# A change to a kernel

A Trainium2 kernel in Tile for eight cores. Each change is traced through the code before it is run; then its result is given, and at the end why.

## The inputs

From the reference program:

~~~python
kernel_name = 'mk_flamingo_gated_d1_seqx_r4_60c537'
~~~

The reference program's inputs, by name, type and shape, before any split over the cores:

~~~text
x: bfloat16 [4, 512, 256]
ctx_512: bfloat16 [4, 512, 128]
g_xattn: bfloat16 [1]
g_ffn: bfloat16 [1]
L0_xattn_Wk: bfloat16 [256, 256]
L0_xattn_bk: bfloat16 [256]
L0_xattn_Wq: bfloat16 [256, 256]
L0_xattn_bq: bfloat16 [256]
L0_xattn_Wv: bfloat16 [256, 256]
L0_xattn_bv: bfloat16 [256]
L0_xattn_Wck: bfloat16 [128, 256]
L0_xattn_bck: bfloat16 [256]
L0_xattn_Wcq: bfloat16 [256, 256]
L0_xattn_bcq: bfloat16 [256]
L0_xattn_Wcv: bfloat16 [128, 256]
L0_xattn_bcv: bfloat16 [256]
L0_xattn_Wp: bfloat16 [256, 256]
L0_xattn_bp: bfloat16 [256]
L0_ffn_Wg: bfloat16 [256, 8]
L0_ffn_Ws1: bfloat16 [256, 512]
L0_ffn_Ws3: bfloat16 [256, 512]
L0_ffn_Ws2: bfloat16 [512, 256]
L0_ffn_We1: bfloat16 [8, 256, 512]
L0_ffn_We3: bfloat16 [8, 256, 512]
L0_ffn_We2: bfloat16 [8, 512, 256]
~~~

## The kernel

This version passes the check below.

~~~python
from contextlib import ExitStack
import concourse.bass as bass
import concourse.tile as tile
from concourse import dve_ops, mybir
from concourse.expressions import RuntimeValue
from concourse.libnrt import ArmIdentity, TRN2_NUM_CORES_PER_NODE, get_dma_mask_from_physical
from concourse.masks import make_identity
BF = mybir.dt.bfloat16
HF = mybir.dt.float16
F32 = mybir.dt.float32
I32 = mybir.dt.int32
AF = mybir.ActivationFunctionType
OP = mybir.AluOpType
AX = mybir.AxisListType
ds = bass.ds
EPS = 1e-5
def input_shard_spec():
    return {
        "x": (("core_a", "core_b"), None, None),
        "ctx_512": (("core_a", "core_b"), None, None),
    }
def kernel(tc, ins, outs):
    nc = tc.nc
    x, ctx = ins["x"][:], ins["ctx_512"][:]
    out = outs[0][:]
    pid = nc.partition_id()
    par = pid % 2
    W = {k.replace("L0_xattn_", "").replace("L0_ffn_", ""): v[:] for k, v in ins.items()}
    with (
        tc.sbuf_pool(name="const", bufs=1) as cp,
        tc.sbuf_pool(name="work", bufs=1) as wp,
        tc.sbuf_pool(name="rot", bufs=3) as rp,
    ):
        def ctile(shape, dt, name):
            return cp.tile(shape, dt, name=name)
        stack = ExitStack()
        stack.enter_context(tc.manual_schedule())
        ppool = ExitStack()
        pp = ppool.enter_context(tc.psum_pool(name="ps", bufs=1))
        def big(shape, dt, name):
            return pp.tile(shape, dt, name=name, tag="big", bufs=3)
        xs = ctile([128, 4, 256], BF, "xs")
        xv = x[0].rearrange("(j p) d -> p j d", p=128)
        cs = ctile([128, 4, 128], BF, "cs")
        nc.sync.dma_start(out=xs[:, 0:2], in_=xv[:, 0:2])
        nc.scalar.dma_start(out=xs[:, 2:4], in_=xv[:, 2:4])
        nc.sync.dma_start(out=cs[:], in_=ctx[0].rearrange("(j p) d -> p j d", p=128))
        def loadw(name, kt, n, eng):
            t = ctile([128, kt, n], BF, "w" + name)
            eng.dma_start(out=t[:], in_=W[name].rearrange("(k p) n -> p k n", p=128))
            return t
        wck = loadw("Wck", 1, 256, nc.scalar)
        wcv = loadw("Wcv", 1, 256, nc.scalar)
        wcq = loadw("Wcq", 2, 256, nc.sync)
        wq = loadw("Wq", 2, 256, nc.sync)
        wk = loadw("Wk", 2, 256, nc.sync)
        wv = loadw("Wv", 2, 256, nc.sync)
        xo = ctile([128, 2, 256], BF, "xo")
        nc.sync.dma_start(out=xo[:], in_=x[0].rearrange("(q p t) d -> t p q d", q=2, t=2)[ds(par, 1)].rearrange("t p q d -> (t p) q d"))
        wpj = loadw("Wp", 2, 256, nc.sync)
        wg = loadw("Wg", 2, 8, nc.sync)
        w1, w3, w2 = [None] * 9, [None] * 9, [None] * 9
        for e in range(9):
            if e == 0:
                s1, s3, s2 = W["Ws1"], W["Ws3"], W["Ws2"]
            else:
                s1, s3, s2 = W["We1"][e - 1], W["We3"][e - 1], W["We2"][e - 1]
            w1[e] = ctile([128, 2, 512], BF, f"w1_{e}")
            w3[e] = ctile([128, 2, 512], BF, f"w3_{e}")
            w2[e] = ctile([128, 4, 256], BF, f"w2_{e}")
            nc.sync.dma_start(out=w1[e][:], in_=s1.rearrange("(k p) n -> p k n", p=128))
            nc.sync.dma_start(out=w3[e][:], in_=s3.rearrange("(k p) n -> p k n", p=128))
            nc.sync.dma_start(out=w2[e][:], in_=s2.rearrange("(k p) n -> p k n", p=128))
        wz = ctile([128, 512], HF, "wz")
        nc.vector.memset(wz[:], 0.0)
        epst = ctile([128, 1], F32, "epst")
        nc.vector.memset(epst[:], EPS)
        dume = ctile([128, 1], F32, "dume")
        nc.scalar.activation(dume[:], epst[:], AF.Exp)
        mhalf = ctile([128, 4], F32, "mhalf")
        nc.vector.memset(mhalf[:], -0.5)
        ones_row = ctile([1, 256], HF, "ones_row")
        nc.vector.memset(ones_row[:], 1.0)
        identb = ctile([128, 128], BF, "identb")
        ident = ctile([128, 128], HF, "ident")
        for t in (identb, ident):
            nc.gpsimd.memset(t[:], 0.0)
            nc.gpsimd.affine_select(out=t[:], in_=t[:], compare_op=OP.not_equal, fill=1.0, base=0, pattern=[[-1, 128]], channel_multiplier=1)
        pm_i = ctile([128, 2], I32, "pm_i")
        nc.gpsimd.iota(pm_i[:], pattern=[[0, 2]], base=0, channel_multiplier=1)
        qcol = ctile([128, 2, 2], BF, "qcol")
        for i, n in enumerate(["bcq", "bq"]):
            nc.gpsimd.dma_start(out=qcol[:, i], in_=W[n].rearrange("(m p) -> p m", p=128), allow_slow_non_contiguous=True)
        va = wp.tile([128, 4, 16, 17], HF, name="va")
        vca = wp.tile([128, 4, 16, 17], HF, name="vca")
        nc.gpsimd.memset(vca[:, :, :, 16:17], 1.0)
        nc.gpsimd.memset(va[:, :, :, 16:17], 1.0)
        warm = pp.tile([128, 512], F32, name="warm", tag="acc1")
        def keep_warm(n):
            for _ in range(n):
                nc.tensor.matmul(warm[:], wz[:, 0:128], wz[:], start=True, stop=True)
        keep_warm(8)
        def ln_stats(src, n, tagp, tiles=False, wp=wp):
            st = wp.tile([128, n, 6], F32, name=tagp + "st")
            mv = wp.tile([128, n, 2], F32, name=tagp + "mv")
            ve = wp.tile([128, n], F32, name=tagp + "ve")
            rs = wp.tile([128, n], F32, name=tagp + "rs")
            for j in range(n):
                nc.vector.bn_stats(st[:, j], src[j] if tiles else src[:, j])
            for j in range(n):
                nc.vector.bn_aggr(mv[:, j], st[:, j])
            nc.vector.tensor_scalar(ve[:], mv[:, :, 1], EPS, None, op0=OP.add)
            nc.gpsimd.tensor_tensor(rs[:], ve[:], mhalf[:, 0:n], op=OP.pow)
            return mv, rs
        def ln_apply(dst, src, j, mv, rs, eng):
            eng.tensor_scalar(dst[:, j], src[:, j], mv[:, j, 0:1], rs[:, j:j + 1], op0=OP.subtract, op1=OP.mult)
        xn = wp.tile([128, 4, 256], HF, name="xn")
        xnT = wp.tile([128, 2, 4, 128], HF, name="xnT")
        cT = wp.tile([128, 4, 128], BF, name="cT")
        kT = wp.tile([128, 2, 512], HF, name="kT")
        kcT = wp.tile([128, 2, 512], HF, name="kcT")
        qm = wp.tile([128, 2, 2, 256], HF, name="qm")
        qcm = wp.tile([128, 2, 2, 256], HF, name="qcm")
        tpc = big([128, 4, 128], BF, "tpc")
        for j in range(4):
            nc.tensor.transpose(tpc[:, j], cs[:, j], identb[:])
        keep_warm(2)
        nc.scalar.copy(cT[:], tpc[:])
        pkc = big([128, 2, 512], F32, "pkc")
        for m in range(2):
            nc.tensor.matmul(pkc[:, m], wck[:, 0, 128 * m:128 * m + 128], cT[:].rearrange("p j t -> p (j t)"), start=True, stop=True)
        pmb = ctile([128, 2], I32, "pmb")
        nc.vector.tensor_scalar(pmb[:], pm_i[:], 4, 1, op0=OP.logical_shift_right, op1=OP.bitwise_and)
        pm = ctile([128, 2], F32, "pm")
        nc.vector.tensor_scalar(pm[:, 0:1], pmb[:, 0:1], 0.0, None, op0=OP.is_equal)
        nc.vector.tensor_scalar(pm[:, 1:2], pmb[:, 1:2], 1.0, None, op0=OP.is_equal)
        mv1, rs1 = ln_stats(xs, 4, "a")
        tri = ctile([128, 128], BF, "tri")
        nc.gpsimd.memset(tri[:], 1.0)
        nc.gpsimd.affine_select(out=tri[:], in_=tri[:], compare_op=OP.is_ge, fill=0.0, base=0, pattern=[[1, 128]], channel_multiplier=-1)
        mask = tri[:].rearrange("k (q t) -> k t q", t=2)[:, ds(par, 1), :]
        podd = {kb: [wp.tile([128, 2, 2, 256], BF, name=f"pod{kb}{i}") for i in range(2)] for kb in (1, 3)}
        for kb in (1, 3):
            for i in range(2):
                nc.gpsimd.memset(podd[kb][i][:, :, :, 64 * kb - 64:64 * kb], 0.0)
        ustr = ctile([128, 128], HF, "ustr")
        nc.gpsimd.memset(ustr[:], 1.0)
        nc.gpsimd.affine_select(out=ustr[:], in_=ustr[:], compare_op=OP.is_gt, fill=0.0, base=0, pattern=[[1, 128]], channel_multiplier=-1)
        ones_sq = ctile([128, 128], HF, "ones_sq")
        nc.gpsimd.memset(ones_sq[:], 1.0)
        iotaf = ctile([128, 513], HF, "iotaf")
        nc.gpsimd.iota(iotaf[:], pattern=[[1, 513]], base=0, channel_multiplier=0, allow_small_or_imprecise_dtypes=True)
        iota8 = ctile([128, 8], F32, "iota8")
        nc.gpsimd.iota(iota8[:], pattern=[[1, 8]], base=0, channel_multiplier=0, allow_small_or_imprecise_dtypes=True)
        ones8 = ctile([128, 8], F32, "ones8")
        nc.gpsimd.memset(ones8[:], 1.0)
        gcol = ctile([128, 2], BF, "gcol")
        nc.gpsimd.dma_start(out=gcol[:, 0:1], in_=W["g_xattn"].unsqueeze(0).to_broadcast([128, 1]), allow_slow_non_contiguous=True)
        nc.gpsimd.dma_start(out=gcol[:, 1:2], in_=W["g_ffn"].unsqueeze(0).to_broadcast([128, 1]), allow_slow_non_contiguous=True)
        bcol = ctile([128, 2, 2], BF, "bcol")
        for i, n in enumerate(["bv", "bcv"]):
            nc.gpsimd.dma_start(out=bcol[:, i, :], in_=W[n].rearrange("(m p) -> p m", p=128), allow_slow_non_contiguous=True)
        bprow = ctile([1, 256], BF, "bprow")
        nc.gpsimd.dma_start(out=bprow[:], in_=W["bp"].unsqueeze(0))
        nc.scalar.copy(kcT[:], pkc[:])
        pvc = big([128, 4, 256], F32, "pvc")
        for j in range(4):
            nc.tensor.matmul(pvc[:, j], cT[:, j], wcv[:, 0], start=True, stop=True)
        keep_warm(2)
        for j in range(4):
            ln_apply(xn, xs, j, mv1, rs1, nc.vector)
        for jj in range(2):
            tpx = pp.tile([128, 2, 2, 128], HF, name="tpx0", tag="acc0") if jj == 0 else big([128, 2, 2, 128], HF, "tpx1")
            for j in range(2):
                for k in range(2):
                    nc.tensor.transpose(tpx[:, k, j], xn[:, 2 * jj + j, 128 * k:128 * k + 128], ident[:])
            (nc.vector.tensor_copy if jj == 1 else nc.scalar.copy)(xnT[:, :, 2 * jj:2 * jj + 2], tpx[:])
        nc.scalar.copy(vca[:, 0:2, :, 0:16], pvc[:, 0:2].rearrange("p j (h d) -> p j h d", h=16))
        nc.scalar.copy(vca[:, 2:4, :, 0:16], pvc[:, 2:4].rearrange("p j (h d) -> p j h d", h=16))
        def qmm(w, bi, m, p):
            for k in range(2):
                nc.tensor.matmul(p, w[:, k, 128 * m:128 * m + 128], xnT[:, k].rearrange("p j (i t) -> p t (j i)", t=2)[:, ds(par, 1), :], start=(k == 0), stop=(k == 1))
        def qevac(dst, bi, m, p):
            nc.vector.scalar_tensor_tensor(dst[:, :, m], p.unsqueeze(1).to_broadcast([128, 2, 256]), qcolf[:, bi, m:m + 1], pm[:].unsqueeze(2).to_broadcast([128, 2, 256]), op0=OP.add, op1=OP.mult)
        qcolf = ctile([128, 2, 2], F32, "qcolf")
        nc.vector.tensor_copy(qcolf[:], qcol[:])
        pqc = big([128, 2, 512], F32, "pqc")
        for m in range(2):
            qmm(wcq, 0, m, pqc[:, m, 0:256])
        pqs = pp.tile([128, 2, 256], F32, name="pqs", tag="acc1")
        for m in range(2):
            qmm(wq, 1, m, pqs[:, m])
        for m in range(2):
            qevac(qcm, 0, m, pqc[:, m, 0:256])
        tg = ctile([128, 2], F32, "tg")
        def kmm(m, k, p):
            nc.tensor.matmul(p, wk[:, k, 128 * m:128 * m + 128], xnT[:, k].rearrange("p j t -> p (j t)"), start=(k == 0), stop=(k == 1))
        pk0 = big([128, 512], F32, "pk0")
        for k in range(2):
            kmm(0, k, pk0[:])
        nc.scalar.copy(kT[:, 0], pk0[:])
        late = {}
        def kproj1(k):
            if k == 0:
                late["k"] = pp.tile([128, 512], F32, name="pk1", tag="acc1")
            kmm(1, k, late["k"][:])
            if k == 1:
                nc.vector.tensor_copy(kT[:, 1], late["k"][:])
        def vproj(j):
            if j % 2 == 0:
                late["v"] = pp.tile([128, 2, 256], F32, name="pv", tag="acc1")
            p = late["v"]
            for k in range(2):
                nc.tensor.matmul(p[:, j % 2], xnT[:, k, j], wv[:, k], start=(k == 0), stop=(k == 1))
            if j % 2:
                nc.vector.tensor_copy(va[:, j - 1:j + 1, :, 0:16], p[:].rearrange("p j (h d) -> p j h d", h=16))
        for m in range(2):
            qevac(qm, 1, m, pqs[:, m])
        hooks = {i: [] for i in range(33)}
        for j in range(4):
            hooks[j].append(lambda j=j: vproj(j))
        for k in range(2):
            hooks[17 + k].append(lambda k=k: kproj1(k))
        cni = wp.tile([1, 8], I32, name="cni")
        ofi = wp.tile([1, 8], I32, name="ofi")
        def shape_loader(eng, strides):
            nm = eng.engine.name
            regs = [eng.alloc_register(f"cnt{nm}{i}") for i in range(8)]
            const = {}
            for v in (1, 2, *strides):
                if v and v not in const:
                    const[v] = eng.alloc_register(f"k{v}{nm}")
                    eng.reg_mov(const[v], v)
            one = (const[1], const[1])
            sh = [[eng.shape_register(8 * k + i) for i in range(8)] for k in range(len(strides))]
            def load(i):
                eng.load(regs[i:i + 4], cni[0:1, i:i + 4])
                for k, st in enumerate(strides):
                    row = (const[st], const[2]) if st else one
                    eng.move_shape(sh[k][i:i + 4], [[(const[1], r), row, one, one] for r in regs[i:i + 4]])
            return *sh, load
        psh, pload = shape_loader(nc.tensor, (0,))
        vsh, vsh2, vload = shape_loader(nc.vector, (256, 260))
        ash, ash2, aload = shape_loader(nc.scalar, (256, 260))
        aofr = [nc.scalar.alloc_register(f"yoff{i}") for i in range(8)]
        aof = [RuntimeValue.of_register_unchecked(r, min_val=0, max_val=512) for r in aofr]
        aof7r = nc.vector.alloc_register("yoff7v")
        aof7 = RuntimeValue.of_register_unchecked(aof7r, min_val=0, max_val=512)
        lmin = wp.tile([1, 1], F32, name="lmin")
        flag = wp.tile([1, 1], I32, name="flag")
        okg = wp.tile([128, 64], F32, name="okg")
        okl = wp.tile([128, 64], F32, name="okl")
        okh = wp.tile([128, 64], HF, name="okh")
        state = {}
        def ffn(po, big, close_psum, scope, sp, mine, fast):
            x1 = sp.tile([128, 2, 256], F32, name="x1")
            xn2 = sp.tile([128, 2, 256], HF, name="xn2")
            xT2 = sp.tile([128, 2, 256], HF, name="xT2")
            mv2, rs2 = ln_stats([po[0][:], po[1][:]], 2, "b", True, sp)
            tx = [big([128, 2, 128], HF, f"tx{i}") for i in range(2)]
            nb2 = sp.tile([128, 1], F32, name="nb2")
            nc.vector.scalar_tensor_tensor(nb2[:], mv2[:, 1, 0:1], -1.0, rs2[:, 1:2], op0=OP.mult, op1=OP.mult)
            nc.vector.tensor_scalar(xn2[:, 0], po[0][:], mv2[:, 0, 0:1], rs2[:, 0:1], op0=OP.subtract, op1=OP.mult)
            nc.scalar.activation(xn2[:, 1], po[1][:], AF.Identity, scale=rs2[:, 1:2], bias=nb2[:])
            for qt in range(2):
                for k in range(2):
                    nc.tensor.transpose(tx[qt][:, k], xn2[:, qt, 128 * k:128 * k + 128], ident[:])
            nc.vector.tensor_copy(xT2[:, :, 0:128], tx[0][:])
            nc.scalar.copy(xT2[:, :, 128:256], tx[1][:])
            pg = big([128, 2, 8], F32, "pg")
            for qt in range(2):
                for k in range(2):
                    nc.tensor.matmul(pg[:, qt], xT2[:, k, 128 * qt:128 * qt + 128], wg[:, k], start=(k == 0), stop=(k == 1))
            for qt in range(2):
                nc.scalar.copy(x1[:, qt], po[qt][:])
            lg = sp.tile([128, 2, 8], F32, name="lg")
            t8 = sp.tile([128, 2, 8], F32, name="t8")
            ix = sp.tile([128, 2, 8], mybir.dt.uint32, name="ix")
            oh = sp.tile([128, 2, 2, 8], HF, name="oh")
            mk = sp.tile([128, 2, 8], HF, name="mk")
            rm = sp.tile([128, 2, 8], F32, name="rm")
            nc.vector.tensor_copy(lg[:], pg[:])
            for qt in range(2):
                nc.vector.max(t8[:, qt], lg[:, qt])
            for qt in range(2):
                nc.vector.max_index(ix[:, qt], t8[:, qt], lg[:, qt])
            nc.vector.tensor_tensor(oh[:], ix[:, :, 0:2].unsqueeze(3).to_broadcast([128, 2, 2, 8]), iota8[:].unsqueeze(1).unsqueeze(1).to_broadcast([128, 2, 2, 8]), op=OP.is_equal)
            nc.vector.tensor_tensor(mk[:], oh[:, :, 0], oh[:, :, 1], op=OP.add)
            close_psum()
            pm_ = scope.enter_context(tc.psum_pool(name="psm", bufs=1, reuse_waits="tile"))
            def bank(shape, dt, name, tag, bufs=1):
                return pm_.tile(shape, dt, name=name, tag=tag, bufs=bufs)
            def gate_up(e, xg, c2, sr):
                p1 = bank([128, 2, 256], F32, "p1", "p1", 2)
                p3 = bank([128, 2, 256], F32, "p3", "p3", 2)
                dyn = (lambda ap: ap) if sr is None else (lambda ap: ap.shape_from_register(sr))
                for p, w in ((p1, w1[e]), (p3, w3[e])):
                    for ci in range(2):
                        c = 2 * c2 + ci
                        for k in range(2):
                            nc.tensor.matmul(dyn(p[:, ci]), w[:, k, 128 * c:128 * c + 128], dyn(xg[:, k]), start=(k == 0), stop=(k == 1), skip_group_check=True)
                return p1, p3
            def act_mul(e, c2, p1, p3, h):
                st = rp.tile([128, 2, 260], F32, name="s", bufs=3)
                s = st[:, :, 0:256]
                ho = h[:, 2 * c2:2 * c2 + 2]
                if e == 0:
                    nc.scalar.activation(s, p1[:], AF.Silu)
                    nc.vector.tensor_tensor(ho, s, p3[:], op=OP.mult)
                else:
                    v = vsh[e - 1]
                    nc.scalar.activation(s.shape_from_register(ash2[e - 1]), p1[:].shape_from_register(ash[e - 1]), AF.Silu)
                    nc.vector.custom_op(dve_ops.TENSOR_MUL_SAT, out=ho.shape_from_register(v), in0=p3[:].shape_from_register(v), in1=s.shape_from_register(vsh2[e - 1]), s0=3.0e38, s1=-3.0e38)
            oneh, xgs, hs = {}, {}, {}
            def onehot(e):
                if e >= 8:
                    return
                P = oneh[e] = rp.tile([128, 2, 256], BF, name="ohe", bufs=4)
                for qt in range(2):
                    nc.vector.tensor_scalar(P[:, qt], iotaf[:, 1:257], rm[:, qt, e:e + 1], None, op0=OP.is_equal)
            def gather(e):
                if e >= 8:
                    return
                p = bank([128, 2, 256], F32, "pxg", "xg", 2)
                P = oneh.pop(e)
                for k in range(2):
                    for qt in range(2):
                        nc.tensor.matmul(p[:, k].shape_from_register(psh[e]), xn2[:, qt, 128 * k:128 * k + 128], P[:, qt].shape_from_register(psh[e]), start=(qt == 0), stop=(qt == 1), skip_group_check=True)
                xgs[e] = p
            def xg_evac(e):
                if e >= 8:
                    return
                p = xgs[e]
                xg = xgs[e] = rp.tile([128, 2, 256], BF, name="xg", bufs=4)
                nc.vector.tensor_copy(xg[:].shape_from_register(vsh[e]), p[:].shape_from_register(vsh[e]))
            h0 = sp.tile([128, 4, 256], HF, name="h0")
            g0 = gate_up(0, xT2, 0, None)
            rk = bank([128, 88], F32, "rk", "xg", 2)
            nc.tensor.matmul(rk[:, 0:8], ustr[:], mk[:, 0], start=True, stop=True)
            nc.tensor.matmul(rk[:, 8:16], ustr[:], mk[:, 1], start=True, stop=False)
            nc.tensor.matmul(rk[:, 8:16], ones_sq[:], mk[:, 0], start=False, stop=True)
            nc.tensor.matmul(rk[:, 16:24], ones_sq[:], mk[:, 0], start=True, stop=False)
            nc.tensor.matmul(rk[:, 16:24], ones_sq[:], mk[:, 1], start=False, stop=True)
            nc.tensor.matmul(rk[:, 24:88], ones_sq[:], okh[:], start=True, stop=True)
            g1 = gate_up(0, xT2, 1, None)
            act_mul(0, 0, *g0, h0)
            nc.vector.scalar_tensor_tensor(rm[:], rk[:, 0:16].rearrange("p (q e) -> p q e", q=2), 1.0, mk[:], op0=OP.add, op1=OP.mult)
            nc.vector.tensor_scalar(cni[:], rk[0:1, 16:24], 1.0, None, op0=OP.max)
            onehot(0)
            rks = sp.tile([128, 88], F32, name="rks")
            nc.vector.tensor_copy(rks[:], rk[:])
            vload(0)
            pload(0)
            p2s = [bank([128, 2, 256], F32, f"p2{i}", f"p2{i}") for i in range(2)]
            for i in range(2):
                nc.tensor.matmul(p2s[i][:], wz[:, 0:128], wz[:], start=True, stop=True, skip_group_check=True)
            act_mul(0, 1, *g1, h0)
            aload(0)
            onehot(1)
            gather(0)
            xg_evac(0)
            onehot(2)
            gather(1)
            xg_evac(1)
            vload(4)
            pload(4)
            onehot(3)
            inc = sp.tile([128, 8], F32, name="inc")
            go = sp.tile([128, 2, 8], F32, name="go")
            pr = sp.tile([128, 2, 2, 8], F32, name="pr")
            sl = sp.tile([128, 2, 2], F32, name="sl")
            sg = sp.tile([128, 2, 2], F32, name="sg")
            sm = sp.tile([128, 2], F32, name="sm")
            nc.scalar.activation(sg[:], t8[:, :, 0:2], AF.Tanh, scale=0.5)
            g = nc.gpsimd
            nc.vector.tensor_tensor_scan(inc[:], ones8[:], rks[:, 16:24], 0.0, OP.mult, OP.add)
            g.tensor_tensor(inc[:], inc[:], rks[:, 16:24], op=OP.subtract)
            g.tensor_copy(ofi[:], inc[0:1])
            g.tensor_tensor(go[:], rks[:, 0:16].rearrange("p (q e) -> p q e", q=2), inc[:].unsqueeze(1).to_broadcast([128, 2, 8]), op=OP.add)
            g.tensor_tensor(pr[:], oh[:], go[:].unsqueeze(2).to_broadcast([128, 2, 2, 8]), op=OP.mult)
            Pw = sp.tile([128, 2, 2, 512], HF, name="Pw")
            PwT = sp.tile([128, 4, 256], HF, name="PwT")
            def slots(i):
                if i == 0:
                    nc.vector.tensor_reduce(sl[:], pr[:], axis=AX.X, op=OP.add)
                    nc.vector.tensor_scalar(sg[:], sg[:], 0.5, 0.5, op0=OP.mult, op1=OP.add)
                    nc.vector.tensor_tensor(sm[:], sg[:, :, 0], sg[:, :, 1], op=OP.add)
                    nc.vector.reciprocal(sm[:], sm[:])
                    nc.vector.tensor_tensor(sg[:], sg[:], sm[:].unsqueeze(2).to_broadcast([128, 2, 2]), op=OP.mult)
                elif i < 5:
                    qt, k = divmod(i - 1, 2)
                    nc.vector.tensor_scalar(Pw[:, qt, k], iotaf[:, 0:512], sl[:, qt, k:k + 1], sg[:, qt, k:k + 1], op0=OP.is_equal, op1=OP.mult)
                    if k == 1:
                        g.tensor_tensor(Pw[:, qt, 0], Pw[:, qt, 0], Pw[:, qt, 1], op=OP.add)
                elif i == 5:
                    nc.vector.load(aof7r, ofi[0:1, 7:8])
                    nc.vector.tensor_reduce(lmin[:], rks[0:1, 24:88], axis=AX.X, op=OP.min)
                    nc.vector.tensor_scalar(flag[:], lmin[:], 127.5, None, op0=OP.is_lt)
                elif i == 6 and fast:
                    state["unsafe"] = nc.values_load(flag[:])
            ycomp = sp.tile([128, 2, 768], HF, name="ycomp")
            def down(e):
                h = hs.pop(e)
                for d in range(2):
                    p2 = p2s[(e + d) % 2 if e == 7 else e % 2]
                    for c in range(4):
                        nc.tensor.matmul(p2[:, d].shape_from_register(psh[e]), w2[e + 1][:, c, 128 * d:128 * d + 128], h[:, c].shape_from_register(psh[e]), start=(c == 0), stop=(c == 3), skip_group_check=True)
                    if e == 7:
                        if d == 0:
                            nc.vector.tensor_copy(ycomp[:, d, ds(aof7, 256)], p2[:, d])
                        else:
                            nc.scalar.copy(ycomp[:, d, ds(aof[e], 256)], p2[:, d])
                if e < 7:
                    nc.scalar.copy(ycomp[:, :, ds(aof[e], 256)], p2[:])
            def shared_down(pout, qt):
                for c in range(4):
                    nc.tensor.matmul(pout[:, qt], h0[:, c, 128 * qt:128 * qt + 128], w2[0][:, c], start=False, stop=False, skip_group_check=True)
            for e in range(8):
                h = hs[e] = rp.tile([128, 4, 256], BF, name="h")
                xg = xgs.pop(e)
                for c2 in range(2):
                    gu = gate_up(e + 1, xg, c2, psh[e])
                    act_mul(e + 1, c2, *gu, h)
                    if c2 == 0:
                        gather(e + 2)
                        xg_evac(e + 2)
                        if e == 0:
                            aload(4)
                            for i in range(0, 8, 4):
                                nc.scalar.load(aofr[i:i + 4], ofi[0:1, i:i + 4])
                onehot(e + 4)
                slots(e)
                if e > 0:
                    down(e - 1)
                if e == 5:
                    pout = bank([128, 2, 256], F32, "pout", "xg", 2)
                    nc.tensor.matmul(pout[:].rearrange("p a b -> p (a b)"), wz[:, 0:128], wz[:], start=True, stop=False, skip_group_check=True)
                    shared_down(pout, 0)
                if e == 6:
                    shared_down(pout, 1)
                if e == 7:
                    ptw = bank([128, 4, 256], HF, "ptw", "xg", 2)
                    for b in range(4):
                        for qt in range(2):
                            nc.tensor.transpose(ptw[:, b, 128 * qt:128 * qt + 128], Pw[:, qt, 0, 128 * b:128 * b + 128], ident[:])
                    nc.vector.tensor_copy(PwT[:], ptw[:])
            down(7)
            ysl = sp.tile([128, 2, 4, 128], HF, name="ysl")
            for d in range(2):
                pty = bank([128, 4, 128], HF, "pty", "p1", 2)
                for b in range(4):
                    nc.tensor.transpose(pty[:, b], ycomp[:, d, 128 * b:128 * b + 128], ident[:])
                (nc.scalar.copy if d else nc.vector.tensor_copy)(ysl[:, d], pty[:])
            for d in range(2):
                for qt in range(2):
                    for b in range(4):
                        nc.tensor.matmul(pout[:, qt, 128 * d:128 * d + 128], PwT[:, b, 128 * qt:128 * qt + 128], ysl[:, d, b], start=False, stop=(b == 3), skip_group_check=True)
            for qt in range(2):
                nc.vector.scalar_tensor_tensor(mine[qt][:], pout[:, qt], tf3[:], x1[:, qt], op0=OP.mult, op1=OP.add)
        yc = wp.tile([128, 2, 2, 2, 128], HF, name="yc")
        rall = wp.tile([128, 4, 2, 8], F32, name="rall")
        steps = [(m, ty, kb, gp) for m in range(2) for ty in range(2) for kb in range(4) for gp in range(2)]
        scs, accs = {}, {}
        def scores(i):
            m, ty, kb, gp = steps[i]
            lo = 64 * kb if ty == 1 else 0
            n = 256 - lo
            sc = scs[i] = big([128, 2, 512], F32, "sc")
            kk, qq = (kcT, qcm) if ty == 0 else (kT, qm)
            for pr in range(2):
                for g in range(2):
                    r0 = 32 * (2 * gp + g)
                    nc.tensor.matmul(sc[:, g, pr * n:pr * n + n], kk[r0:r0 + 32, m, 128 * kb:128 * kb + 128], qq[r0:r0 + 32, pr, m, lo:256], start=(pr == 0), stop=(pr == 1), skip_group_check=True)
        def softmax_pv(i):
            m, ty, kb, gp = steps[i]
            lo = 64 * kb if ty == 1 else 0
            n = 256 - lo
            sc = scs.pop(i)
            if kb == 0 and gp == 0:
                acc = accs[ty] = pp.tile([128, 2, 8, 17], F32, name=f"acc{ty}", tag=f"acc{ty}")
                nc.tensor.matmul(acc[:].rearrange("p a b c -> p (a b c)"), ident[:], wz[:, 0:272], start=True, stop=False, skip_group_check=True)
            acc = accs[ty]
            if ty == 1 and kb % 2:
                P = podd[kb][gp]
            else:
                P = rp.tile([128, 2, 2, 256], BF, name="P", bufs=4)
            nc.scalar.activation(P[:, :, :, lo:256], sc[:, :, 0:2 * n].rearrange("p g (r q) -> p g r q", r=2), AF.Exp, scale=0.25)
            if ty == 1:
                pd = P[:, :, :, lo:lo + 64].rearrange("p g r q -> p (g r) q")
                nc.vector.tensor_tensor(pd, pd, mask.to_broadcast([128, 4, 64]), op=OP.mult)
            for g in range(2):
                for pr in range(2):
                    hh = (2 * gp + g) * 2 + pr
                    vv = (vca if ty == 0 else va)[:, kb, 8 * m + hh, :]
                    for qt in range(lo // 128, 2):
                        nc.tensor.matmul(acc[:, qt, hh, :], P[:, g, pr, 128 * qt:128 * qt + 128], vv, start=False, stop=(kb == 3), skip_group_check=True)
        def normalise(m, ty):
            acc = accs[ty]
            r = rall[:, 2 * m + ty]
            nc.vector.reciprocal(r, acc[:, :, :, 16])
            yv = yc[:, m, ty].rearrange("p q (a b) -> p q a b", a=8)
            nc.vector.tensor_tensor(yv, acc[:, :, :, 0:16], r.unsqueeze(3).to_broadcast([128, 2, 8, 16]), op=OP.mult)
        yT = wp.tile([128, 2, 256], HF, name="yT")
        def ytmm(p, m, ty, qt, first, last):
            nc.tensor.matmul(p, yc[:, m, ty, qt], ident[:], start=first, stop=last, skip_group_check=True)
        def ytrans0():
            t = pp.tile([128, 2, 128], F32, name="ty", tag="acc1")
            for qt in range(2):
                for ty in range(2):
                    ytmm(t[:, qt], 0, ty, qt, ty == 0, ty == 1)
            nc.vector.tensor_copy(yT[:, 0].rearrange("p (a b) -> p a b", a=2), t[:])
        def proj_start(qt):
            po[qt] = pp.tile([128, 256], F32, name="po0", tag="acc0") if qt == 0 else big([128, 256], F32, "po1")
            nc.tensor.matmul(po[qt][:], identb[:], xo[:, qt], start=True, stop=False)
        def proj(qt, m):
            nc.tensor.matmul(po[qt][:], yT[:, m, 128 * qt:128 * qt + 128], wps[:, m], start=False, stop=(m == 1))
        def ytrans1(qt):
            t1[qt] = big([128, 128], F32, f"ty{qt}")
            ytmm(t1[qt][:], 1, 0, qt, True, False)
        po, t1 = {}, {}
        brow = wp.tile([1, 256], HF, name="brow")
        bvs = ctile([128, 2], HF, "bvs")
        wps = ctile([128, 2, 256], HF, "wps")
        tf3 = ctile([128, 1], F32, "tf3")
        def hook_g():
            nc.scalar.activation(tg[:], gcol[:], AF.Exp, scale=2.0)
            nc.vector.tensor_scalar(tg[:], tg[:], 1.0, None, op0=OP.add)
            nc.vector.reciprocal(tg[:], tg[:])
            nc.vector.tensor_scalar(tg[:], tg[:], -2.0, 1.0, op0=OP.mult, op1=OP.add)
            nc.vector.tensor_scalar(tf3[:], tg[:, 1:2], 1.0 / 3.0, None, op0=OP.mult)
            nc.gpsimd.tensor_scalar(wps[:], wpj[:], tg[:, 0:1], None, op0=OP.mult)
            nc.vector.tensor_tensor(bvs[:], bcol[:, 0], bcol[:, 1], op=OP.add)
        def hook_b():
            pb = pp.tile([1, 256], F32, name="pb", tag="acc1")
            for k in range(2):
                nc.tensor.matmul(pb[:], bvs[:, k:k + 1], wps[:, k], start=(k == 0), stop=(k == 1))
            nc.vector.scalar_tensor_tensor(brow[:], bprow[:], tg[0:1, 0:1], pb[:], op0=OP.mult, op1=OP.add)
        hooks[10].append(lambda: normalise(0, 0))
        hooks[12].append(hook_g)
        hooks[16].append(lambda: normalise(0, 1))
        hooks[20].append(ytrans0)
        hooks[22].append(hook_b)
        hooks[26].append(lambda: normalise(1, 0))
        hooks[27].append(lambda: proj_start(0))
        hooks[28].append(lambda: proj(0, 0))
        hooks[30].append(lambda: proj_start(1))
        hooks[30].append(lambda: proj(1, 0))
        hooks[31].append(lambda: ytrans1(0))
        scores(0)
        scores(1)
        for i in range(32):
            if i + 2 < 32:
                scores(i + 2)
            for hk in hooks[i]:
                hk()
            softmax_pv(i)
        nc.scalar.activation(dume[:], epst[:], AF.Silu)
        ytrans1(1)
        for qt in range(2):
            nc.tensor.matmul(po[qt][:], ones_row[:, 0:128], brow[:], start=False, stop=False)
        r = rall[:, 3]
        nc.vector.reciprocal(r, accs[1][:, :, :, 16])
        for qt in range(2):
            yv = yc[:, 1, 1, qt].rearrange("p (a b) -> p a b", a=8)
            nc.vector.tensor_tensor(yv, accs[1][:, qt, :, 0:16], r[:, qt].unsqueeze(2).to_broadcast([128, 8, 16]), op=OP.mult)
        for qt in range(2):
            ytmm(t1[qt][:], 1, 1, qt, False, True)
            (nc.scalar.copy if qt else nc.vector.tensor_copy)(yT[:, 1, 128 * qt:128 * qt + 128], t1[qt][:])
        for qt in range(2):
            proj(qt, 1)
        warm2 = pp.tile([128, 512], F32, name="warm2", tag="acc1")
        def keep_warm2(n):
            for _ in range(n):
                nc.tensor.matmul(warm2[:], wz[:, 0:128], wz[:], start=True, stop=True)
        keep_warm2(6)
        rf = rall[:].rearrange("p a b c -> p (a b c)")
        nc.gpsimd.tensor_scalar(okg[:], rf, 1e-20, None, op0=OP.is_ge)
        nc.gpsimd.tensor_scalar(okl[:], rf, 1e20, None, op0=OP.is_le)
        nc.gpsimd.tensor_tensor(okh[:], okg[:], okl[:], op=OP.mult)
        mine = [wp.tile([128, 256], BF, name=f"mine{qt}") for qt in range(2)]
        with ExitStack() as scope:
            ffn(po, big, ppool.close, scope, wp, mine, True)
        with tc.If(state["unsafe"] > 0, preferred_fallthrough_block=False), ExitStack() as scope:
            sp = scope.enter_context(tc.sbuf_pool(name="slow", bufs=1))
            pool2 = ExitStack()
            ps = pool2.enter_context(tc.psum_pool(name="pslow", bufs=1))
            pv2 = sp.tile([128, 2], F32, name="pv2")
            nc.gpsimd.iota(pv2[:], pattern=[[1, 2]], base=0, channel_multiplier=0, allow_small_or_imprecise_dtypes=True)
            see, hid = [], []
            for qt in range(2):
                ik = sp.tile([128, 512], F32, name=f"ik{qt}")
                nc.gpsimd.iota(ik[:], pattern=[[1, 512]], base=-256 * qt, channel_multiplier=-2, allow_small_or_imprecise_dtypes=True)
                c = sp.tile([128, 512], F32, name=f"see{qt}")
                d = sp.tile([128, 512], F32, name=f"hid{qt}")
                nc.vector.tensor_scalar(c[:], ik[:], pv2[:, ds(par, 1)], None, op0=OP.is_le)
                nc.vector.tensor_scalar(d[:], c[:], 1.0, 1e30, op0=OP.subtract, op1=OP.mult)
                see.append(c)
                hid.append(d)
            for ty in range(2):
                kk, qq, vv = (kcT, qcm, vca) if ty == 0 else (kT, qm, va)
                for m in range(2):
                    for hh in range(8):
                        r0, prt = 32 * (hh // 2), hh % 2
                        for qt in range(2):
                            sc = ps.tile([128, 512], F32, name="sc", bufs=2)
                            nc.tensor.matmul(sc[:], qq[r0:r0 + 32, prt, m, 128 * qt:128 * qt + 128], kk[r0:r0 + 32, m, :], start=True, stop=True)
                            src = sc
                            if ty == 1:
                                src = rp.tile([128, 512], F32, name="ssc", bufs=2)
                                nc.vector.tensor_tensor(src[:], sc[:], see[qt][:], op=OP.mult)
                                nc.vector.tensor_tensor(src[:], src[:], hid[qt][:], op=OP.add)
                            mx = rp.tile([128, 1], F32, name="mx", bufs=2)
                            nc.vector.tensor_reduce(mx[:], src[:], axis=AX.X, op=OP.max)
                            nc.vector.tensor_scalar(mx[:], mx[:], -0.25, None, op0=OP.mult)
                            pe = rp.tile([128, 512], BF, name="pe", bufs=2)
                            nc.scalar.activation(pe[:], src[:], AF.Exp, scale=0.25, bias=mx[:])
                            pt = ps.tile([128, 4, 128], BF, name="pt", bufs=2)
                            for kb in range(4):
                                nc.tensor.transpose(pt[:, kb], pe[:, 128 * kb:128 * kb + 128], identb[:])
                            pts = rp.tile([128, 4, 128], BF, name="pts", bufs=2)
                            nc.vector.tensor_copy(pts[:], pt[:])
                            ac = ps.tile([128, 17], F32, name="ac", bufs=2)
                            for kb in range(4):
                                nc.tensor.matmul(ac[:], pts[:, kb], vv[:, kb, 8 * m + hh, :], start=(kb == 0), stop=(kb == 3))
                            rr = rp.tile([128, 1], F32, name="rr", bufs=2)
                            nc.vector.reciprocal(rr[:], ac[:, 16:17])
                            nc.vector.tensor_scalar(yc[:, m, ty, qt, 16 * hh:16 * hh + 16], ac[:, 0:16], rr[:], None, op0=OP.mult)
            po2 = [ps.tile([128, 256], F32, name=f"po{qt}", tag=("sc", "pt")[qt], bufs=2) for qt in range(2)]
            for m in range(2):
                t = ps.tile([128, 2, 128], F32, name="ty", tag="ac", bufs=2)
                for qt in range(2):
                    for ty in range(2):
                        ytmm(t[:, qt], m, ty, qt, ty == 0, ty == 1)
                nc.vector.tensor_copy(yT[:, m].rearrange("p (a b) -> p a b", a=2), t[:])
            for qt in range(2):
                nc.tensor.matmul(po2[qt][:], identb[:], xo[:, qt], start=True, stop=False)
                nc.tensor.matmul(po2[qt][:], ones_row[:, 0:128], brow[:], start=False, stop=False)
                for m in range(2):
                    nc.tensor.matmul(po2[qt][:], yT[:, m, 128 * qt:128 * qt + 128], wps[:, m], start=False, stop=(m == 1))
            ffn(po2, lambda shape, dt, name: ps.tile(shape, dt, name=name, tag="ac", bufs=2), pool2.close, scope, sp, mine, False)
        stack.close()
        every = [wp.tile([128, 8, 256], BF, name=f"every{q}") for q in range(2)]
        ov = out.rearrange("b (q p t) d -> q p b (t d)", q=2, t=2)
        ev = [every[q][:].rearrange("p (b t) d -> p b (t d)", t=2) for q in range(2)]
        core_at = {}
        for k in range(4 * TRN2_NUM_CORES_PER_NODE):
            a = ArmIdentity(k, n=4 * TRN2_NUM_CORES_PER_NODE)
            core_at[a.pa.node_id, a.logical] = a.pa
        ET = mybir.EngineType
        with tc.collective(replica_groups=[list(range(8))], shared_outs=[every[0][:], every[1][:]], sems=2) as cc:
            for arm in tc.SwitchCoreId([ET.Pool, ET.SP, ET.Activation]):
                node, first, rank = arm.pa.node_id, arm.logical - arm.logical % 8, arm.logical % 8
                peers = [core_at[node, first + r] for r in range(8)]
                masks = [get_dma_mask_from_physical(p.phys, peers[0].phys) for p in peers]
                for q in range(2):
                    cc.remote_dma(every[q][:, rank, :], mine[q][:], remote_sem=cc.sems[q], pid=peers[0].pnc, routing_id=peers[0].rid, dma_engine_mask=masks[rank])
                if rank == 0:
                    for q in range(2):
                        cc.wait_inc(cc.sems[q], sum(m.bit_count() for m in masks), acquire=[every[q][:]])
                    for q, eng in ((0, nc.sync), (1, nc.scalar)):
                        eng.dma_start(out=ov[q], in_=ev[q])
~~~

## The check

Each version is built for the chip and then run in the instruction-level simulator with its race detector on. The run must end, and the outputs must be finite and agree with the reference within bounds. A version can fail by a data race, a semaphore race, a deadlock, NaN or inf, wrong values, a read of memory that it has not written, or a refusal by the build. The simulator fills memory that was never written with NaN and refuses most reads of bytes that still belong to an earlier tile. Tile gives a tile its slot at its first write; tiles of one tag take their slots in the order in which the code first writes them, while other ready work may be reordered; a deadlock over slots is found when the kernel is built.

## Change 1, to the kernel above

~~~diff
--- before.py
+++ after.py
@@ -343,50 +343,49 @@
             nc.tensor.matmul(rk[:, 16:24], ones_sq[:], mk[:, 1], start=False, stop=True)
             nc.tensor.matmul(rk[:, 24:88], ones_sq[:], okh[:], start=True, stop=True)
             g1 = gate_up(0, xT2, 1, None)
-            act_mul(0, 0, *g0, h0)
-            nc.vector.scalar_tensor_tensor(rm[:], rk[:, 0:16].rearrange("p (q e) -> p q e", q=2), 1.0, mk[:], op0=OP.add, op1=OP.mult)
-            nc.vector.tensor_scalar(cni[:], rk[0:1, 16:24], 1.0, None, op0=OP.max)
-            onehot(0)
-            rks = sp.tile([128, 88], F32, name="rks")
-            nc.vector.tensor_copy(rks[:], rk[:])
-            vload(0)
-            pload(0)
             p2s = [bank([128, 2, 256], F32, f"p2{i}", f"p2{i}") for i in range(2)]
             for i in range(2):
                 nc.tensor.matmul(p2s[i][:], wz[:, 0:128], wz[:], start=True, stop=True, skip_group_check=True)
-            act_mul(0, 1, *g1, h0)
-            aload(0)
-            onehot(1)
-            gather(0)
-            xg_evac(0)
-            onehot(2)
-            gather(1)
-            xg_evac(1)
-            vload(4)
-            pload(4)
-            onehot(3)
             inc = sp.tile([128, 8], F32, name="inc")
             go = sp.tile([128, 2, 8], F32, name="go")
             pr = sp.tile([128, 2, 2, 8], F32, name="pr")
             sl = sp.tile([128, 2, 2], F32, name="sl")
             sg = sp.tile([128, 2, 2], F32, name="sg")
             sm = sp.tile([128, 2], F32, name="sm")
+            Pw = sp.tile([128, 2, 2, 512], HF, name="Pw")
+            PwT = sp.tile([128, 4, 256], HF, name="PwT")
+            rks = sp.tile([128, 88], F32, name="rks")
+            g = nc.gpsimd
+            act_mul(0, 0, *g0, h0)
+            nc.vector.scalar_tensor_tensor(rm[:], rk[:, 0:16].rearrange("p (q e) -> p q e", q=2), 1.0, mk[:], op0=OP.add, op1=OP.mult)
+            nc.vector.tensor_scalar(cni[:], rk[0:1, 16:24], 1.0, None, op0=OP.max)
+            onehot(0)
+            nc.scalar.copy(rks[:], rk[:])
             nc.scalar.activation(sg[:], t8[:, :, 0:2], AF.Tanh, scale=0.5)
-            g = nc.gpsimd
+            vload(0)
+            pload(0)
+            gather(0)
+            onehot(1)
+            xg_evac(0)
+            act_mul(0, 1, *g1, h0)
+            aload(0)
+            aload(4)
+            gather(1)
+            xg_evac(1)
             nc.vector.tensor_tensor_scan(inc[:], ones8[:], rks[:, 16:24], 0.0, OP.mult, OP.add)
+            onehot(2)
+            vload(4)
+            pload(4)
+            g.tensor_scalar(sg[:], sg[:], 0.5, 0.5, op0=OP.mult, op1=OP.add)
+            g.tensor_tensor(sm[:], sg[:, :, 0], sg[:, :, 1], op=OP.add)
+            g.tensor_tensor(sg[:], sg[:], sm[:].unsqueeze(2).to_broadcast([128, 2, 2]), op=OP.divide)
             g.tensor_tensor(inc[:], inc[:], rks[:, 16:24], op=OP.subtract)
             g.tensor_copy(ofi[:], inc[0:1])
             g.tensor_tensor(go[:], rks[:, 0:16].rearrange("p (q e) -> p q e", q=2), inc[:].unsqueeze(1).to_broadcast([128, 2, 8]), op=OP.add)
             g.tensor_tensor(pr[:], oh[:], go[:].unsqueeze(2).to_broadcast([128, 2, 2, 8]), op=OP.mult)
-            Pw = sp.tile([128, 2, 2, 512], HF, name="Pw")
-            PwT = sp.tile([128, 4, 256], HF, name="PwT")
             def slots(i):
                 if i == 0:
                     nc.vector.tensor_reduce(sl[:], pr[:], axis=AX.X, op=OP.add)
-                    nc.vector.tensor_scalar(sg[:], sg[:], 0.5, 0.5, op0=OP.mult, op1=OP.add)
-                    nc.vector.tensor_tensor(sm[:], sg[:, :, 0], sg[:, :, 1], op=OP.add)
-                    nc.vector.reciprocal(sm[:], sm[:])
-                    nc.vector.tensor_tensor(sg[:], sg[:], sm[:].unsqueeze(2).to_broadcast([128, 2, 2]), op=OP.mult)
                 elif i < 5:
                     qt, k = divmod(i - 1, 2)
                     nc.vector.tensor_scalar(Pw[:, qt, k], iotaf[:, 0:512], sl[:, qt, k:k + 1], sg[:, qt, k:k + 1], op0=OP.is_equal, op1=OP.mult)
@@ -402,7 +401,7 @@
             def down(e):
                 h = hs.pop(e)
                 for d in range(2):
-                    p2 = p2s[(e + d) % 2 if e == 7 else e % 2]
+                    p2 = bank([128, 2, 256], F32, "p2x", "p3", 2) if e == 7 and d == 1 else p2s[e % 2]
                     for c in range(4):
                         nc.tensor.matmul(p2[:, d].shape_from_register(psh[e]), w2[e + 1][:, c, 128 * d:128 * d + 128], h[:, c].shape_from_register(psh[e]), start=(c == 0), stop=(c == 3), skip_group_check=True)
                     if e == 7:
@@ -424,10 +423,10 @@
                     if c2 == 0:
                         gather(e + 2)
                         xg_evac(e + 2)
-                        if e == 0:
-                            aload(4)
-                            for i in range(0, 8, 4):
-                                nc.scalar.load(aofr[i:i + 4], ofi[0:1, i:i + 4])
+                if e == 0:
+                    for i in range(0, 8, 4):
+                        nc.scalar.load(aofr[i:i + 4], ofi[0:1, i:i + 4])
+                    onehot(3)
                 onehot(e + 4)
                 slots(e)
                 if e > 0:
@@ -450,7 +449,7 @@
                 pty = bank([128, 4, 128], HF, "pty", "p1", 2)
                 for b in range(4):
                     nc.tensor.transpose(pty[:, b], ycomp[:, d, 128 * b:128 * b + 128], ident[:])
-                (nc.scalar.copy if d else nc.vector.tensor_copy)(ysl[:, d], pty[:])
+                nc.vector.tensor_copy(ysl[:, d], pty[:])
             for d in range(2):
                 for qt in range(2):
                     for b in range(4):
~~~

### Trace

1. The diff, hunk by hunk.
 - Prologue of `ffn`: the two `p2s` zero matmuls and the tile declarations move up. `rks` is now written by `nc.scalar.copy`, where `nc.vector.tensor_copy` wrote it. `gather(0)`, `xg_evac(0)`, the `onehot` calls, `act_mul(0, 1, ...)` and the loads are permuted; `aload(4)` joins `aload(0)`. The `sg`/`sm` normalisation leaves `slots(0)` (VectorE, reciprocal) and runs on GpSimd with `OP.divide`.
 - `down`: for `e == 7`, `d == 1`, `p2` becomes a fresh tile `p2x` of tag `p3` in place of `p2s[0]`.
 - Expert loop: the `aofr` loads move after the `c2` loop of `e == 0`; `onehot(3)` moves there too.
 - Tail: both `ysl` evacuations go on VectorE.

2. Moved zero matmuls. `p2s[i][:]` is written whole, 2 x 256 fp32 = 2 KiB, one bank each. Tags in `psm` come to p1 2, p3 2, xg 2, p20 1, p21 1, which is 8 banks. The change adds no tag, so the total stays 8. Only `wz` is read, and that was set at the start. `po` in the old pool is last read by the `x1` copies, issued before. Tile supplies the waits for the reused banks. This closes.

3. `rks` on ScalarE. It reads PSUM `rk` (88 fp32) into SBUF, which ScalarE may do. VectorE reads the same bank for `rm` and `cni`; do the two collide? Both reads are of one tile, and Tile orders accesses of one bank from two engines. All six `rk` matmuls precede the copy, so all 88 columns are written. It closes.

4. Do the moved readers of `cni` find it written? `vload(0)`, `pload(0)`, `aload(0)`, `aload(4)`, `vload(4)` and `pload(4)` all follow the `cni` instruction, which fills all 8 entries. `psh[0..3]` is loaded before `gather(0)`, `vsh[0..3]` before `xg_evac(0)`, `ash`/`ash2[0..7]` before the first `act_mul(1, ...)`. Indices 4..7 are loaded before the loop. PE stalls at `pload(0)` until VectorE writes `cni`, which needs `g0`/`rk` matmuls already issued on PE. No cycle.

5. One-hot order and slots. Tag `ohe` has 4 buffers. `onehot(0)` precedes `gather(0)`, `onehot(1)` precedes `gather(1)`, and `onehot(2)` is written before the loop whose trip 0 calls `gather(2)`. `onehot(3)` comes at the end of trip 0, and trip 1 calls `gather(3)`. `onehot(4)` right after takes the slot of `ohe` 0, whose reader `gather(0)` is long issued. At trip 4 `onehot(8)` returns. Closed.

6. Tag `xg` in PSUM, 2 slots: `rk`, `pxg0`, then `pxg1` over `rk`. Every reader of `rk` (`rm`, `cni`, `rks`) is issued before `gather(1)`, so the slot can come free. `pxg2` then takes `pxg0`'s slot after `xg_evac(0)`. Tags p1/p3: `g0` and `g1` fill both slots; trip 0's `gate_up` waits for `act_mul(0, 0)`, already issued. No slot deadlock.

7. GpSimd chain. ScalarE writes all of `sg` by Tanh; GpSimd then does `0.5*sg+0.5`, the sum into `sm`, and `sg/sm`. All operands are SBUF fp32, so the no-PSUM rule is respected. The Trainium skill does not say whether `divide` is accepted in a GpSimd `tensor_tensor`; nothing printed refuses it. The arithmetic equals reciprocal and multiply. Each core reads partitions it wrote itself, and Tile orders the dependencies. `sg` is first read by VectorE in `slots(1)`. The scan writes `inc` on VectorE from `rks` before GpSimd subtracts. `pr` is ready for `slots(0)`. Closed.

8. The `aofr` loads. `ofi` is written by GpSimd in the prologue; the loads come in trip 0, and the first use `ds(aof[0], 256)` is in `down(0)` at trip 1. ScalarE waits for GpSimd, which waits for the VectorE scan and the earlier ScalarE `rks` and Tanh. None of those stands behind the load. Closed.

9. `p2x`: is its slot available? Tag `p3` has been taken by 2 tiles in the shared expert and 2 in each of 8 trips, 18 in all. `p2x` is number 19 and takes the slot of number 17, the `p3` of trip 7, `c2 = 0`. Its reader `act_mul(8, 0, ...)` is already issued, so the slot comes free and there is no deadlock.

10. Which columns of `p2x` are written, and which read? The writer is
 `nc.tensor.matmul(p2[:, d].shape_from_register(psh[e]), ...)`.
 `pload` builds that shape with `r` as the last count, where `r` is `cni[7]`, the number of tokens routed to expert 7, at least 1. So the four matmuls write columns 0..r-1 of `p2x[:, 1]`. The reader is
 `nc.scalar.copy(ycomp[:, d, ds(aof[e], 256)], p2[:, d])`,
 with no shape register: 256 columns. There are 256 tokens with two choices over 8 experts, an average of 64 per expert. With r = 64, columns 64..255 are read without any write through `p2x`.

11. Does anything else fill those columns for this tile? For `p2s` the full-width `wz` matmuls do so, which is why their 256-wide reads are good: stale columns there belong to the same tile. No such matmul names `p2x`; its only writers are the four register-shaped ones. The `first_mm` clear does not help: per the Trainium skill's PSUM page it clears the bits and leaves the data of unwritten bytes unchanged.

12. What do the bytes hold? `p2x[:, 1]` spans the second half of the bank, where tile 17 wrote `p3[:, 1]`, also only r columns, over older `p3` tiles. Columns past r were written in full by a shared-expert tile. They are finite, but they belong to earlier tiles of the tag. The check refuses most reads of bytes that still belong to an earlier tile.

13. Would the values alone have been harmless? `aof[7]` is the sum of the first seven counts; adding expert 7's count gives 512. Stale columns land at 512 and up in `ycomp`, width 768, and the final transposes read only columns 0..511. So no wrong output follows; the fault is the read itself. The other uses of `p3` do not do this: for e > 0 `act_mul` reads `p3` with the register `v`, the same count the matmuls wrote, and for `e == 0` the matmuls and the read are both full width.

14. Is the fault conditional? Only r = 256, every token choosing expert 7, would cover the read. `down(7)` is on the fast path that always runs. `d == 0` still uses `p2s[1]`, which was zeroed whole and so is sound.

15. The tail: both `pty` tiles (tag p1, fp16, 1 KiB) are fully written by four transposes and copied on VectorE, which may read PSUM. `ysl` is covered for both `d`. Closed.

16. Weighing. The reordering, the engine moves and the slots close. `OP.divide` on GpSimd stays a small doubt, with no line against it. The finding of steps 10 to 12 holds on every schedule: ScalarE copies 256 columns of `p2x[:, 1]` when about 64 were written in that tile. The forecast is a refused read of an earlier tile's PSUM bytes in `down(7)`, `d == 1`.

Verdict before the run: it reads memory that it has not written, or goes out of bounds (chance of passing: 6 in 100).

### Result

The version was refused by the build.

~~~text
AssertionError: tensor_tensor on nc.gpsimd: divide with in0 dt.float32, in1 dt.float32 and out dt.float32 has no Pool-engine datapath: with a floating-point out the Pool engine runs only pow, or add, subtract and mult on floating-point inputs (neuron-cc: NCC_IBIR766 "the Pool engine only supports pow/add/subtract/mult for float TensorTensor", or NCC_IXCG966 / NCC_IXCG083 when in0 is a 32- or 64-bit integer); use nc.vector.tensor_tensor
~~~

## Trying a fix

The message refuses `tensor_tensor` on `nc.gpsimd` with `divide`, in0, in1 and out all float32: with a floating-point out, Pool runs only pow, add, subtract and mult. The change's only such line is `g.tensor_tensor(sg[:], sg[:], sm[:]...divide)`; `sg` and `sm` are F32 tiles. The other new Pool lines use add and mult. A repair has to supply 1/`sm` another way: `nc.vector.reciprocal(sm[:], sm[:])`, as before the change, lets the scaling stay on GpSimd as a mult. The build stopped before `down(7)`, where steps 10 to 12 hold: `p2x[:, 1]` gets only `cni[7]` columns, while the copy reads 256. A full-width `wz` matmul, as `p2s` has, must come before the four matmuls, and keeps the fresh `p3` bank.

~~~diff
--- before.py
+++ after.py
@@ -379,5 +379,6 @@
             g.tensor_scalar(sg[:], sg[:], 0.5, 0.5, op0=OP.mult, op1=OP.add)
             g.tensor_tensor(sm[:], sg[:, :, 0], sg[:, :, 1], op=OP.add)
-            g.tensor_tensor(sg[:], sg[:], sm[:].unsqueeze(2).to_broadcast([128, 2, 2]), op=OP.divide)
+            nc.vector.reciprocal(sm[:], sm[:])
+            g.tensor_tensor(sg[:], sg[:], sm[:].unsqueeze(2).to_broadcast([128, 2, 2]), op=OP.mult)
             g.tensor_tensor(inc[:], inc[:], rks[:, 16:24], op=OP.subtract)
             g.tensor_copy(ofi[:], inc[0:1])
@@ -403,4 +404,6 @@
                 for d in range(2):
                     p2 = bank([128, 2, 256], F32, "p2x", "p3", 2) if e == 7 and d == 1 else p2s[e % 2]
+                    if e == 7 and d == 1:
+                        nc.tensor.matmul(p2[:], wz[:, 0:128], wz[:], start=True, stop=True, skip_group_check=True)
                     for c in range(4):
                         nc.tensor.matmul(p2[:, d].shape_from_register(psh[e]), w2[e + 1][:, c, 128 * d:128 * d + 128], h[:, c].shape_from_register(psh[e]), start=(c == 0), stop=(c == 3), skip_group_check=True)
~~~

Pool keeps only add, subtract and mult here, and VectorE's reciprocal waits on a chain that needs only the earlier Tanh, so no cycle forms. The zero matmul fills all 512 columns of `p2x` after `act_mul(8, 0, ...)` frees its slot; the bank count stays 8. Stale columns land at 512 and beyond in `ycomp`, which nobody reads. What remains is a register or slot fault in the reordered prologue that the refusal hid, judged small. Chance of passing: 86 in 100.

The patched version passed the check.

The run confirms that the build accepts the kernel and the check passes, though not on a chip; no run tested the zero matmul alone. The refusal is cured. VectorE takes back the reciprocal and waits for GpSimd's sum; `OP.pow` with a -1.0 tile could keep it there. With the zero matmul, the columns of `p2x[:, 1]` past the count are zeros; stale columns remain only for `d == 0`, in `p2s[1]`.

## Why change 1 failed

The rule comes from the message: Pool has no datapath for a floating-point divide in `tensor_tensor`. The refusal falls on the single instruction, so no ordering, slot or count enters into it.

Before the change, VectorE did the whole normalisation in `slots(0)`, as a reciprocal followed by an `OP.mult`, so Pool was never asked to divide.

On a chip. The build refuses this version, so no program exists and nothing reaches a chip.

The trace in hindsight. Step 7 went wrong. It met the line, found that "nothing printed refuses it", and went on to "Closed". Step 16 then reduced a new operation to "a small doubt". The code gave a hint: every float `tensor_tensor` on Pool in the passing kernel uses `pow`, `add`, `subtract` or `mult`, and `ln_stats` computes its inverse root by `OP.pow` with `mhalf`. Divide was the only operation new to Pool's `tensor_tensor` and deserved first place, since a build refusal precedes any run.

Steps 10 to 12 name a second fault, the partly written `p2x`. The build stopped first, so no run tested it. The patched version does not have it: one `wz` matmul writes all 512 columns of `p2x` before the register-shaped matmuls, as each `p2s` tile has.

To carry over. When a change moves arithmetic to GpSimd, check each `op=` with its dtypes against what that engine accepts for floats, and treat an operation used nowhere else on that engine in the passing kernel as open, above any fault that needs a run to show.
